# A change to a kernel

A Trainium2 kernel in Tile. Each change is traced through the code before it is run; then its result is given, and at the end why.

## The kernel

This version passes the check below. Parts that the changes do not touch are left out, as marked.

~~~python
from contextlib import ExitStack
import concourse.bass as bass
import concourse.tile as tile
from concourse import mybir
from concourse.masks import make_identity
from concourse._compat import with_exitstack
F32 = mybir.dt.float32
F16 = mybir.dt.float16
BF16 = mybir.dt.bfloat16
I32 = mybir.dt.int32
U32 = mybir.dt.uint32
AF = mybir.ActivationFunctionType
OP = mybir.AluOpType
AX = mybir.AxisListType
PSUM = bass.MemoryType.PSUM
DRAM = bass.MemoryType.DRAM
N = 625
D = 768
P = 128
TP = 125
NT = N // TP
NC = D // P
HALF = D // 2
NL = 3
GH = 4
GC = D // GH
NEXP = 8
FF = 4 * D
# ... lines 29 to 34 left out
def kernel_body(ctx: ExitStack, tc: tile.TileContext, a: dict, out: bass.AP):
    nc = tc.nc
    const = ctx.enter_context(tc.tile_pool(name="const", bufs=1))
    xpool = ctx.enter_context(tc.tile_pool(name="xpool", bufs=1))
    fms = ExitStack()
    small = ctx.enter_context(tc.tile_pool(name="small", bufs=4))
    dram = ctx.enter_context(tc.tile_pool(name="dram", bufs=1, space=DRAM))
    fm = fms.enter_context(tc.tile_pool(name="fm", bufs=1))
    wpool = fms.enter_context(tc.tile_pool(name="wpool", bufs=3))
    def big(name, home):
        return fm.tile([P, NC, N], F32, tag=f"big{home}", name=name)
    def big_sums(name, home):
        return big(name, home).rearrange("p k n -> p (k n)")[:, 0:12 * 2 * TP].rearrange("p (i k n) -> p i k n", i=4, k=3)
    def load_w(view, name):
        shape = list(view.shape)
        w = wpool.tile([P, NC * HALF], F32, tag="w", name=name)
        flat = w[:, : shape[1] * shape[2]]
        w3 = flat.rearrange("p (k c) -> p k c", k=shape[1])
        nc.sync.dma_start(w3, view)
        return w3
    def rows(w, c0, c1):
        return w[:, c0:c1].rearrange("(k p) c -> p k c", p=P)
# ... lines 57 to 60 left out
        n = vec.shape[-1]
        t = pool.tile([P, n], F32, tag=name, name=name)
        nc.gpsimd.dma_start(t, vec.partition_broadcast(P))
        return t
    def row_stats(src, name):
        st = small.tile([TP, 2, 6], F32, tag="st", name=f"st_{name}")
        for j in range(2):
            nc.vector.bn_stats(st[:, j, :], src[:, j * HALF:(j + 1) * HALF])
        mv = small.tile([TP, 2], F32, tag="mv", name=f"mv_{name}")
        nc.vector.bn_aggr(mv, st.rearrange("p a b -> p (a b)"))
        ve = small.tile([TP, 1], F32, tag="ve", name=f"ve_{name}")
        nc.vector.tensor_scalar_add(ve, mv[:, 1:2], 1e-5)
        rs = small.tile([TP, 1], F32, tag="rs", name=f"rs_{name}")
        nc.gpsimd.tensor_tensor(rs, ve, mhalf[0:TP, 0:1], OP.pow)
        return mv, rs
    def mm_cm(ps, w, rhs, nk, c0, k0=0, first=True, last=True):
        for k in range(nk):
            for lo, hi in ((0, BANK), (BANK, N)):
                nc.tensor.matmul(
                    ps[:, lo:hi], w[:, k, c0:c0 + P], rhs[:, k0 + k, lo:hi],
                    start=(first and k == 0), stop=(last and k == nk - 1),
                )
    ident = const.tile([P, P], F32, name="ident")
    make_identity(nc, ident)
    mhalf = const.tile([P, NC], F32, name="mhalf")
    nc.vector.memset(mhalf, -0.5)
    esb = ExitStack()
    adj = esb.enter_context(tc.tile_pool(name="adj", bufs=1))
    AT = adj.tile([TP, NT, N], F32, name="AT")
    pse_ = ExitStack()
    psb = pse_.enter_context(tc.tile_pool(name="psb", bufs=4, space=PSUM))
    psm = pse_.enter_context(tc.tile_pool(name="psm", bufs=2, space=PSUM))
    def b1(name):
        return psb.tile([P, BANK], F32, tag="b1", name=name)
    def mm(name):
        return psm.tile([P, 2 * BANK], F32, tag="mm", name=name)
    def blocks(ps):
        return ps[:, 0:NT * P].rearrange("p (t n) -> p t n", t=NT)[:, :, 0:TP]
    es = ExitStack()
    apool = es.enter_context(tc.tile_pool(name="apool", bufs=1, reuse_waits="tile"))
    maskb = apool.tile([TP, NT, N], BF16, name="maskb")
# ... lines 102 to 117 stand in the diff
    far = apool.tile([TP, NJ], F32, name="far")
    nc.gpsimd.iota(far, pattern=[[1, NJ]], base=0, channel_multiplier=0,
                   allow_small_or_imprecise_dtypes=True)
# ... lines 121 to 129 stand in the diff
    def blocks_of(j):
        mid = PER * j + 0.5 * PER
# ... lines 132 to 145 stand in the diff
        nc.vector.tensor_scalar(far, far, float(SPREAD), None, op0=OP.is_gt)
        far_s = small.tile([TP, 1], F32, tag="fs", name="far_s")
        nc.vector.tensor_reduce(far_s, far, AX.X, OP.add)
        ps = b1("psfar")
# ... lines 150 to 159 stand in the diff
        return os_
    def count(ps, b, os_, dst, j, first, last):
        od_ = ohp.tile([TP, TP], F16, tag="od", name=f"od{j}_{b}")
# ... lines 163 to 168 stand in the diff
        nc.vector.tensor_add(far, far, dst_all)
        for b in range(NT):
            ps = mm(f"far{b}")
            for j in range(NJ):
                count(ps, b, sources(j), far, j, j == 0, j == NJ - 1)
            nc.vector.tensor_add(A[:, b, :], A[:, b, :], ps[0:TP, 0:N])
    ab = {}
    def load_vectors(l):
        for s, nm in enumerate(("a_src", "a_dst")):
            ab[l, s] = apool.tile([P, D], F32, tag=f"ab{s}", name=f"ab{l}{s}", bufs=1)
            nc.gpsimd.dma_start(ab[l, s], a[f"L0_gnn_{nm}{l}"].rearrange("h c -> (h c)").partition_broadcast(P))
    brow = apool.tile([60, P], F32, name="brow")
    r0 = 0
    for nm in ("L0_gnn_b_ah", "L0_gnn_b0", "L0_gnn_b1", "L0_gnn_b2", "L0_ffn_W1_b", "L0_ffn_W2_b",
               "L0_ffn_ln1_w", "L0_ffn_ln1_b", "L0_ffn_ln2_w", "L0_ffn_ln2_b"):
        v = a[nm] if nm != "L0_ffn_W1_b" else a[nm][2 * D:3 * D]
        nc.gpsimd.dma_start(brow[r0:r0 + NC, :], v.rearrange("(c p) -> c p", p=P))
        r0 += NC
    bcol = const.tile([P, 60], F32, name="bcol")
    B_AH, B_G, B_V, B_W2, LN1W, LN1B, LN2W, LN2B = 0, 6, 24, 30, 36, 42, 48, 54
    b_proj = bcast_row(apool, a["L0_mix_b_proj"], "b_proj")
    AHEAD = 7
    due = {}
    def later(j, fn):
        due.setdefault(j, []).append(fn)
    def adjacency(b, ps):
        nc.vector.tensor_add(A[:, b, :], A[:, b, :], ps[0:TP, 0:N])
        nc.vector.tensor_scalar(maskb[:, b, :], A[:, b, :], 0.5, NEG, op0=OP.is_lt, op1=OP.mult)
        for s0, s1 in ((0, 3), (3, NT)):
            pt = b1(f"psA{b}_{s0}").rearrange("p (s n) -> p s n", s=4)
            for s in range(s0, s1):
                nc.tensor.transpose(pt[0:TP, s - s0, 0:TP], A[:, b, s * TP:(s + 1) * TP], ident[0:TP, 0:TP])
            nc.scalar.copy(AT[:, s0:s1, b * TP:(b + 1) * TP], pt[0:TP, 0:s1 - s0, 0:TP])
    cnt = {}
    def count_edges(j):
        os_ = sources(j)
        for b in blocks_of(j):
            if j == first_of[b]:
                cnt[b] = mm(f"cnt{b}")
            count(cnt[b], b, os_, dst_f, j, j == first_of[b], j == last_of[b])
# ... lines 209 to 217 stand in the diff
                nc.tensor.transpose(pt[:, c - c0, 0:TP], xn[:, c * P:(c + 1) * P], ident[0:TP, 0:TP])
            nc.scalar.copy(xnT[:, c0:c1, t * TP:(t + 1) * TP], pt[:, 0:c1 - c0, 0:TP])
    wa = const.tile([P, NC, 2 * NL * GH], F32, name="wa")
    wal = {}
    def load_fold(n):
        if n >= NL * NC:
            return
        l, k = divmod(n, NC)
        if k == 0:
            load_vectors(l)
        wal[n] = ohp.tile([P, D], F32, tag="wal", name=f"wal{n}", bufs=3)
        nc.sync.dma_start(wal[n], a[f"L0_gnn_W{l}"][k * P:(k + 1) * P, :])
    def fold_vectors(n):
        load_fold(n + 2)
        l, k = divmod(n, NC)
        for s in range(2):
            for h in range(GH):
                jk = ohp.tile([P, GC], F32, tag="jk", name=f"jk{n}{s}{h}", bufs=2)
                col = s * NL * GH + l * GH + h
                nc.vector.tensor_tensor_reduce(
                    jk, wal[n][:, h * GC:(h + 1) * GC], ab[l, s][:, h * GC:(h + 1) * GC],
                    1.0, 0.0, OP.mult, OP.add, wa[:, k, col:col + 1])
    HV = ((0, NH2), (NH2, N))
    def half_product(name, w, c0, hv):
        ps = b1(name)
        lo, hi = HV[hv]
        for k in range(NC):
            nc.tensor.matmul(ps[:, 0:hi - lo], w[:, k, c0:c0 + P], xnT[:, k, lo:hi],
# ... lines 246 to 256 stand in the diff
    wq = a["L0_mix_w_qkv"].rearrange("(k p) (s c) -> p k s c", p=P, s=3)
    mix = {}
    def mixer_slice(c, s, hv, j):
        if s == 0 and hv == 0:
            wt = wpool.tile([P, NC * HALF], F32, tag="w", name=f"wqkv{c}")
            w4 = wt.rearrange("p (s k c) -> p s k c", s=3, k=NC)
            for r in range(3):
                nc.sync.dma_start(w4[:, r], wq[:, :, r, c * P:(c + 1) * P])
            ss = small.tile([P, 2, 2, 2], F32, tag="ss", name=f"ss{c}")
            mix[c] = [w4, ss]
        w4, ss = mix[c][:2]
        lo, hi = HV[hv]
        ps = half_product(f"psq{c}_{s}{hv}", w4[:, s], 0, hv)
        if s == 2:
            later(j + AHEAD, lambda: nc.vector.tensor_mul(yT[:, c, lo:hi], ps, mix[c][4][:, lo:hi]))
            return
        if hv == 0:
            mix[c].append(mxp.tile([P, N], F32, tag="qk", name=f"qk{c}_{s}", bufs=3))
        v = mix[c][2 + s]
        nc.scalar.activation(v[:, lo:hi], ps, AF.Copy, accum_out=ss[:, 1, hv, s:s + 1])
        jq = mxp.tile([P, NH2], BF16, tag="jq", name=f"jq{c}_{s}{hv}", bufs=1)
        nc.scalar.activation(jq[:, 0:hi - lo], v[:, lo:hi], AF.Square, accum_out=ss[:, 0, hv, s:s + 1])
        if s == 1 and hv == 1:
            sx = small.tile([P, 2, 2], F32, tag="sx", name=f"sx{c}")
            rn = small.tile([P, 2], F32, tag="rn", name=f"rn{c}")
            sn = small.tile([P, 2], F32, tag="sn", name=f"sn{c}")
            di = small.tile([P, 1], F32, tag="di", name=f"di{c}")
            cq = small.tile([P, 1], F32, tag="cq", name=f"cq{c}")
            kk = mxp.tile([P, N], F32, tag="kk", name=f"kk{c}", bufs=2)
            mix[c].append(kk)
            def norms():
                nc.vector.tensor_add(sx, ss[:, :, 0, :], ss[:, :, 1, :])
                nc.gpsimd.tensor_tensor(rn, sx[:, 0, :], mhalf[:, 0:2], OP.pow)
                nc.scalar.activation(kk, v, AF.Square, scale=rn[:, 1:2])
            def factor():
                nc.vector.tensor_mul(sn, sx[:, 1, :], rn)
                nc.vector.tensor_scalar(di, sn[:, 0:1], sn[:, 1:2], float(N), op0=OP.mult, op1=OP.add)
                nc.vector.reciprocal(di, di)
                nc.vector.tensor_mul(cq, rn[:, 0:1], di)
                nc.vector.scalar_tensor_tensor(kk, mix[c][2], cq, kk, op0=OP.mult, op1=OP.mult)
            later(j + AHEAD, norms)
            later(j + AHEAD + 2, factor)
    NH = NL * GH
    asd = const.tile([TP, NT, 2 * NH], F32, name="asd")
    as02 = const.tile([TP, NT, NH], F32, name="as02")
    mx = const.tile([TP, NT, NH], F32, name="mx")
    row_d = dram.tile([2 * NH, N], F32, name="row_d")
    asT = apool.tile([2 * NH, N], F32, name="asT")
    def terms(hv):
        lo, hi = HV[hv]
        ps = b1(f"psas{hv}")
        for k in range(NC):
            nc.tensor.matmul(ps[0:2 * NH, 0:hi - lo], wa[:, k, :], x1T[:, k, lo:hi], start=(k == 0), stop=(k == NC - 1))
        nc.scalar.copy(asT[:, lo:hi], ps[0:2 * NH, 0:hi - lo])
    def node_terms():
        nc.gpsimd.dma_start(row_d, asT)
        ps = b1("psad")
        for t in range(NT):
            nc.tensor.transpose(ps[0:TP, t * 2 * NH:(t + 1) * 2 * NH], asT[:, t * TP:(t + 1) * TP],
                                ident[0:2 * NH, 0:2 * NH])
        nc.scalar.copy(asd.rearrange("p t h -> p (t h)"), ps[0:TP, 0:NT * 2 * NH])
        nc.scalar.mul(as02, asd[:, :, 0:NH], 0.2)
    def head_row(p, half):
        row = mxp.tile([TP, N], F32, tag="row", name=f"row{p}_{half}", bufs=3)
        nc.gpsimd.dma_start(row, row_d[p].partition_broadcast(TP))
        return row
    def head_max(p, row, blks):
# ... lines 324 to 330 stand in the diff
    def run_due(j):
        for t in sorted(due):
            if t <= j:
# ... lines 334 to 358 stand in the diff
                terms((j - 84) // 3)
            if j == 90:
                node_terms()
# ... lines 362 to 371 stand in the diff
    assert next(work, None) is None and p0 == NH
    def b_side(b11, b12, b21, b22, t1, t2, t3, t4):
        nc.vector.tensor_sub(t1, b11, b12)
        nc.vector.scalar_tensor_tensor(t2, t1, -1.0, b22, op0=OP.mult, op1=OP.subtract)
        nc.vector.tensor_sub(t3, b12, b22)
        nc.vector.tensor_add(t4, t2, b21)
    def column_sums(wp, t):
        b_side(wp[0][:, 0:3], wp[1][:, 0:3], wp[0][:, 3:6], wp[1][:, 3:6], *(t[:, i] for i in range(4)))
    def node_sums(src, sv):
        a11, a21, a12, a22 = (src[:, 3 * j:3 * j + 3, 2 * TP * i:2 * TP * (i + 1)] for j in range(2) for i in range(2))
        nc.vector.tensor_add(sv[:, 0], a21, a22)
        nc.vector.tensor_add(sv[:, 1], sv[:, 0], a11)
# ... lines 384 to 399 stand in the diff
    adn = asd[:, :, NH:2 * NH]
    nc.vector.tensor_add(mx, mx, adn)
    nc.vector.scalar_tensor_tensor(mx, mx, 0.2, mx, op0=OP.mult, op1=OP.max)
    r12 = const.tile([TP, NT, 2, NH], F32, name="r12")
    for t in range(NT):
# ... lines 405 to 425 stand in the diff
        for k in range(NC):
            nc.tensor.matmul(ps[0:TP, 0:HALF], src[:, k, t * TP:(t + 1) * TP], w[:, k, :],
                             start=(first and k == 0), stop=(last and k == NC - 1))
    def h_tile(u, t):
        home = h_homes.pop(0)
        h = gp.tile([TP, 2, GC + 1], F32, tag=f"h{home}", name=f"h{u}_{t}")
        nc.gpsimd.memset(h[:, :, GC:GC + 1], 1.0)
        hs[u, t] = (h, home)
        return h[:, :, 0:GC]
    def layer_h(l):
        w = [load_w(rows(a[f"L0_gnn_W{l}"], g * HALF, (g + 1) * HALF), f"wg{l}{g}") for g in range(2)]
        t23 = wpool.tile([P, NC * HALF], F32, tag="w", name=f"tg{l}").rearrange("p (i k c) -> p i k c", i=2, k=3)
        t4 = gp.tile([P, 3, HALF], F32, tag="t4", name=f"t4{l}")
        ts = (t1_x, t23[:, 0], t23[:, 1], t4)
        p1, al = [], []
        def two(x):
            return x.rearrange("p (a b) -> p a b", a=2)
        def product(ps, st, mv, first):
            for k in range(3):
                nc.tensor.matmul(ps, st(k), mv(k), start=(first and k == 0), stop=(k == 2), skip_group_check=True)
        def of_x(r, c, i):
            return lambda k: x1T[:, 3 * c + k, (2 * r + i) * TP:(2 * r + i + 1) * TP]
        def of_sums(s_, i):
            return lambda k: sums1[:, s_ - 2, k, i * TP:(i + 1) * TP]
        def of_w(r, g):
            return lambda k: w[g][:, 3 * r + k, :]
        def of_t(n):
            return lambda k: ts[n - 1][:, k, :]
        def left():
            b_side(w[0][:, 0:3], w[1][:, 0:3], w[0][:, 3:6], w[1][:, 3:6], *ts)
            for i in range(2):
                al.append(b1(f"alh{l}{i}")[0:TP, 0:HALF])
                product(al[i], of_x(0, 0, i), of_w(0, 0), True)
                p1.append(gp.tile([TP, HALF], F32, tag="p1", name=f"p1h{l}{i}", bufs=2))
                nc.scalar.copy(p1[i], al[i])
            for i in range(2):
                product(al[i], of_x(0, 1, i), of_w(1, 0), False)
                nc.scalar.copy(h_tile(2 * l, i), two(al[i]))
        def last():
            for g in range(2):
                ps = b1(f"psh{l}{g}")
                plain_block(ps, NT - 1, x1T, w[g])
                nc.scalar.copy(h_tile(2 * l + g, NT - 1), two(ps[0:TP, 0:HALF]))
        def rest(i):
            be, ga, de = (b1(f"{nm}h{l}{i}")[0:TP, 0:HALF] for nm in ("be", "ga", "de"))
# ... lines 471 to 474 left out
            nc.scalar.copy(c22, two(ga))
            product(de, of_sums(3, i), of_t(3), True)
            nc.vector.tensor_add(c22, c22, c12)
            nc.vector.tensor_sub(c22, two(de), c22)
            product(de, of_x(1, 1, i), of_t(4), False)
            nc.vector.tensor_sub(c21, two(de), c12)
            product(ga, of_sums(4, i), of_w(1, 1), False)
            nc.vector.tensor_add(c12, two(ga), c12)
        return left, last, lambda: rest(0), lambda: rest(1)
    def head_p(p):
        rb = gp.tile([TP, 2, N], F32, tag="rb", name=f"rb{p}", bufs=2)
        nc.gpsimd.dma_start(rb, rT_d[:, p, :].partition_broadcast(TP))
        pts = []
        for t in range(NT):
            u1 = gp.tile([TP, N], F32, tag="u1", name=f"u{p}_{t}", bufs=2)
            pt = gp.tile([TP, N], F32, tag="pt", name=f"pt{p}_{t}", bufs=10)
            nc.scalar.activation(u1, rb[:, 0, :], AF.Identity, bias=asd[:, t, p:p + 1])
            nc.vector.scalar_tensor_tensor(pt, rb[:, 1, :], as02[:, t, p:p + 1], u1, op0=OP.add, op1=OP.max)
            nc.scalar.activation(pt, pt, AF.Exp)
            nc.vector.scalar_tensor_tensor(pt, pt, 1.0, AT[:, t, :], op0=OP.min, op1=OP.mult)
            pts.append(pt)
        return pts
    def head_agg(p, pts, node):
        u, hd = divmod(p, 2)
        for i in range(NT):
            ps = b1(f"psg{p}_{i}")
            for s in range(NT):
                nc.tensor.matmul(ps[0:TP, 0:GC + 1], pts[s][:, i * TP:(i + 1) * TP], hs[u, s][0][:, hd, :],
                                 start=(s == 0), stop=(s == NT - 1))
            den = small.tile([TP, 1], F32, tag="den", name=f"den{p}_{i}")
            nc.vector.tensor_scalar_add(den, ps[0:TP, GC:GC + 1], 1e-16)
            nc.vector.reciprocal(den, den)
            nc.scalar.activation(node[i][:, hd * GC:(hd + 1) * GC], ps[0:TP, 0:GC], AF.Copy, scale=den)
    def unit_out(u, node):
        l, g = divmod(u, 2)
        if g == 0:
            nodeT[l] = big(f"nodeT{l}", (0, 2, 1)[l])
        for j in range(3):
            c = g * 3 + j
            ps = mm(f"psnt{u}_{j}")
            for i in range(NT):
                nc.tensor.transpose(blocks(ps)[:, i, :], node[i][:, j * P:(j + 1) * P], ident[0:TP, 0:TP])
# ... lines 517 to 524 stand in the diff
    for p in range(NH):
        u, hd = divmod(p, 2)
        if hd == 0:
            node = [gp.tile([TP, HALF], F32, tag="node", name=f"node{u}_{t}", bufs=7) for t in range(NT)]
        nxt = head_p(p + 1) if p + 1 < NH else None
        if p % GH == 0 and p // GH + 1 < NL:
            parts = layer_h(p // GH + 1)
        if p // GH + 1 < NL:
            parts[p % GH]()
        head_agg(p, pts, node)
        if hd == 1:
            unit_out(u, node)
            h_homes += [hs[u, t][1] for t in range(NT)]
        pts = nxt
    def row_products(name, pool, src, wp, s_, t, place, between=None):
        def st(blk, k, i):
            if blk[0] == "a":
                r, c = int(blk[1]) - 1, int(blk[2]) - 1
                return src[:, 3 * c + k, (2 * r + i) * TP:(2 * r + i + 1) * TP]
            return s_[:, int(blk[1]) - 1, k, i * TP:(i + 1) * TP]
        def mv(blk, k):
            if blk[0] == "b":
                return wp[int(blk[2]) - 1][:, 3 * (int(blk[1]) - 1) + k, :]
            return t[:, int(blk[1]) - 1, k, :]
        def product(ps, i, sa, sb, first):
            for k in range(3):
                nc.tensor.matmul(ps, st(sa, k, i), mv(sb, k), start=(first and k == 0), stop=(k == 2),
                                 skip_group_check=True)
        def tmp(nm, i):
            return pool.tile([TP, HALF], F32, tag=nm, name=f"{nm}{i}_{name}", bufs=2)
        def put(tg, ps):
            dst, base = place(*tg)
            nc.vector.tensor_add(dst, ps, base)
        al, p1, m1 = [], [], mm(f"m1_{name}")
        for i in range(2):
            al.append((b1(f"al_{name}") if i == 0 else m1)[0:TP, 0:HALF])
            product(al[i], i, "a11", "b11", True)
            p1.append(tmp("p1", i))
            nc.scalar.copy(p1[i], al[i])
        for i in range(2):
            product(al[i], i, "a12", "b21", False)
# ... lines 566 to 568 left out
        for i in range(2):
            if i == 0:
                be, ga, de = (b1(f"{nm}_{name}")[0:TP, 0:HALF] for nm in ("be", "ga", "de"))
            else:
                m2 = mm(f"m2_{name}")
                be, ga, de = m1[0:TP, BANK:BANK + HALF], m2[0:TP, 0:HALF], m2[0:TP, BANK:BANK + HALF]
# ... lines 575 to 579 left out
            nc.scalar.copy(p5, ga)
# ... lines 581 to 593 left out
    def w_out(l, g, pool=None):
        v = rows(a["L0_gnn_W_out"][l * D:(l + 1) * D, :], g * HALF, (g + 1) * HALF)
        if pool is None:
            return load_w(v, f"wout{g}_{l}")
        w = pool.tile([P, NC, HALF], F32, tag="wr", name=f"wout{g}_{l}", bufs=2)
# ... lines 599 to 605 left out
    wo.append([w_out(1, g, wop) for g in range(2)])
    acc = wop.tile([TP, NT, D], F32, name="acc")
    b_out = bcast_row(wop, a["L0_gnn_b_out"], "b_out")
    def fifth(ls):
        for g in range(2):
            ps = b1(f"pso{g}_{ls[0]}")
            for l in ls:
                plain_block(ps, NT - 1, nodeT[l], wo[l][g], l == ls[0], l == ls[-1])
            cs = slice(g * HALF, (g + 1) * HALF)
            nc.vector.tensor_add(acc[:, NT - 1, cs], ps[0:TP, 0:HALF], acc[:, NT - 1, cs] if ls[0] else b_out[0:TP, cs])
    sums = big_sums("sums", 3)
    for l in range(NL):
        tw = wop.tile([P, 4, 3, HALF], F32, tag="tw", name=f"tw{l}", bufs=1)
        column_sums(wo[l], tw)
        node_sums(nodeT[l], sums)
        if l == 1:
            wo.append([w_out(2, 0), w_out(2, 1)])
        def place(t, g, l=l):
            cs = slice(g * HALF, (g + 1) * HALF)
            return acc[:, t, cs], (acc[:, t, cs] if l else b_out[0:TP, cs])
        row_products(f"o{l}", wop, nodeT[l], wo[l], sums, tw, place, (lambda: fifth([0])) if l == 0 else None)
    def to_cm(src, dst, t, name):
        ps = mm(name)
        p6 = ps[:, 0:NC * P].rearrange("p (c n) -> p c n", c=NC)
        for c in range(NC):
            nc.tensor.transpose(p6[:, c, 0:TP], src[:, c * P:(c + 1) * P], ident[0:TP, 0:TP])
        nc.scalar.copy(dst[:, :, t * TP:(t + 1) * TP], p6[:, :, 0:TP])
    xlT = big("xlT", 0)
    def next_rows(t):
        nc.vector.scalar_tensor_tensor(xs[:, t, :], acc[:, t, :], 0.0, xs[:, t, :], op0=OP.max, op1=OP.add)
        mv, rs = row_stats(xs[:, t, :], f"l{t}")
        xl = wop.tile([TP, D], F32, tag="xl", name=f"xl{t}", bufs=4)
        nc.vector.tensor_scalar(xl, xs[:, t, :], mv[:, 0:1], rs, op0=OP.subtract, op1=OP.mult)
# ... lines 639 to 647 left out
    b_qk = bcast_row(fp, a["L0_ffn_W1_b"][0:2 * D], "b_qk")
# ... lines 649 to 654 left out
    qk = fp.tile([TP, NT, 2 * D], F32, name="qk_rows")
    scr = dram.tile([D, N], F32, name="scr")
    def sums_of_columns(name):
        return fp.tile([P, 4 * 3 * HALF], F32, tag="tv", name=name)
    def qk_rows(g):
        w = [load_w(rows(a["L0_ffn_W1_w"], (g + 2 * i) * HALF, (g + 2 * i + 1) * HALF), f"w1_{g + 2 * i}") for i in range(2)]
# ... lines 661 to 664 left out
        def place(t, i):
            cs = slice((g + 2 * i) * HALF, (g + 2 * i + 1) * HALF)
            return qk[:, t, cs], b_qk[0:TP, cs]
        def last_block():
            for i in range(2):
                ps = b1(f"psqk{g}{i}")
                plain_block(ps, NT - 1, xlT, w[i])
                dst, base = place(NT - 1, i)
                nc.vector.tensor_add(dst, ps[0:TP, 0:HALF], base)
        row_products(f"qk{g}", fp, xlT, w, sums, tw, place, last_block)
    prob = {}
    def scores(c):
        ps = b1(f"pss{c}")
        for t in range(NT):
            nc.tensor.matmul(ps[:, 0:P], qk[:, t, c * P:(c + 1) * P], qk[:, t, D + c * P:D + (c + 1) * P],
                             start=(t == 0), stop=(t == NT - 1))
        sc = prob[c] = fp.tile([P, P], F32, tag="sc", name=f"sc{c}", bufs=NC)
        nc.vector.scalar_tensor_tensor(sc, ps[:, 0:P], float(N) ** -0.5, hmask, op0=OP.mult, op1=OP.add)
        nm = small.tile([P, 1], F32, tag="nm", name=f"nm{c}")
        nc.vector.tensor_reduce(nm, sc, AX.X, OP.max, negate=True)
        sm = small.tile([P, 1], F32, tag="sm", name=f"sm{c}")
        nc.scalar.activation(sc, sc, AF.Exp, bias=nm, accum_out=sm)
        nc.vector.reciprocal(sm, sm)
        nc.vector.tensor_scalar_mul(sc, sc, sm)
    def turn(c):
        pt = b1(f"pst{c}")
        nc.tensor.transpose(pt[:, 0:P], prob[c], ident)
        scT = prob[c] = fp.tile([P, P], F32, tag="scT", name=f"scT{c}", bufs=NC)
        nc.scalar.copy(scT, pt[:, 0:P])
    def values(c):
        g, cc = divmod(c, 3)
        if cc == 0:
            wv[g] = load_w(rows(a["L0_ffn_W1_w"], 2 * D + g * HALF, 2 * D + (g + 1) * HALF), f"w1v{g}")
        ps = mm(f"psvt{c}")
        mm_cm(ps, wv[g], xlT, NC, cc * P)
        nc.scalar.activation(vT[:, c, :], ps[:, 0:N], AF.Identity, bias=bcol[:, B_V + c:B_V + c + 1])
    def weigh(c):
        po = mm(f"psoa{c}")
# ... lines 703 to 707 left out
    o2 = scr.rearrange("c n -> (c n)").rearrange("(n c) -> n c", c=D)
    o2T = big("o2T", 1)
    def back(t):
        orow = fp.tile([TP, D], F32, tag="rowt", name=f"orow{t}", bufs=3)
# ... lines 712 to 723 left out
    w2 = [load_w(rows(a["L0_ffn_W2_w"], 0, HALF), "w2_0")]
    orow = {}
    for c in range(NC):
# ... lines 727 to 730 left out
        if c == 3:
            w2.append(load_w(rows(a["L0_ffn_W2_w"], HALF, D), "w2_1"))
# ... lines 733 to 742 left out
    nc.vector.tensor_tensor(rww, rw, bcol[:, LN1W:LN1W + NC].to_broadcast([P, NC, NEXP]), OP.mult)
    r_sums = const.tile([1, 2, NEXP], F32, name="r_sums")
    ps = b1("psrs")
    for s in range(2):
        for k in range(NC):
            lhs, rhs = ((ones_col, rww), (bcol[:, LN1B + k:LN1B + k + 1], rw))[s]
# ... lines 749 to 751 left out
    def all_mean(v, n, name, bank=b1):
        ps = bank(f"psam_{name}")
# ... lines 754 to 757 left out
    def global_norm(stats, shift, wc, bc, ntot, name):
        mv = small.tile([P, 2], F32, tag="gmv", name=f"gmv_{name}")
        nc.vector.bn_aggr(mv, stats.rearrange("p a b -> p (a b)"))
        nc.vector.tensor_sub(mv[:, 0:1], mv[:, 0:1], shift)
        nc.vector.scalar_tensor_tensor(mv[:, 1:2], mv[:, 0:1], mv[:, 0:1], mv[:, 1:2], op0=OP.mult, op1=OP.add)
        am = all_mean(mv, 2, name)
        gv = small.tile([P, 1], F32, tag="gv", name=f"gv_{name}")
        nc.vector.scalar_tensor_tensor(gv, am[:, 0:1], am[:, 0:1], am[:, 1:2], op0=OP.mult, op1=OP.subtract)
        nc.vector.tensor_scalar(gv, gv, -ntot / (ntot - 1.0), 1e-12, op0=OP.mult, op1=OP.add)
        gr = small.tile([P, 1], F32, tag="gr", name=f"gr_{name}")
        nc.gpsimd.tensor_tensor(gr, gv, mhalf[:, 0:1], OP.pow)
# ... lines 769 to 771 left out
    def scale_bias(gm, gr, wc, bc, name):
        sc_ = small.tile([P, NC], F32, tag="gsc", name=f"gsc_{name}")
        nc.vector.tensor_scalar_mul(sc_, bcol[:, wc:wc + NC], gr)
        bi_ = small.tile([P, NC], F32, tag="gbi", name=f"gbi_{name}")
        nc.vector.tensor_scalar_mul(bi_, sc_, gm)
        nc.vector.tensor_sub(bi_, bcol[:, bc:bc + NC], bi_)
        return sc_, bi_
    hT = big("hT", 2)
# ... lines 780 to 782 left out
    for hv in range(2):
        lo, hi = HV[hv]
        for c in range(NC):
            if hv == 0 and c == 0:
                orow[NT - 1] = back(NT - 1)
            g, cc = divmod(c, 3)
            ps = b1(f"psw2{hv}{c}")
# ... lines 790 to 792 left out
            nc.vector.scalar_tensor_tensor(hT[:, c, lo:hi], ps[:, 0:hi - lo], bcol[:, B_W2 + c:B_W2 + c + 1],
                                           xlT[:, c, lo:hi], op0=OP.add, op1=OP.add)
            nc.vector.bn_stats(st1[:, hv, c, :], hT[:, c, lo:hi])
            if hv == 0 and c == 3:
                to_cm(orow[NT - 1], o2T, NT - 1, f"pso2{NT - 1}")
            if hv == 1:
# ... lines 799 to 803 left out
    gm, gr = global_norm(st1.rearrange("p a b c -> p (a b) c"), shift, LN1W, LN1B, float(N * D), "n1")
    ps_r = b1("psrt")
# ... lines 806 to 812 left out
    nc.vector.scalar_tensor_tensor(lg, r_sums[:, 0, :], ngm, ps_r[0:1, 0:NEXP], op0=OP.mult, op1=OP.add)
    nc.vector.scalar_tensor_tensor(lg, lg, gr[0:1], r_sums[:, 1, :], op0=OP.mult, op1=OP.add)
# ... lines 815 to 821 left out
    for c in range(NC):
        if c in (0, 1, 2, 5):
            nc.scalar.activation(x3[:, c, 0:N], hT[:, c, :], AF.Identity, bias=gbi[:, c:c + 1], scale=gsc[:, c:c + 1])
        else:
            nc.vector.tensor_scalar(x3[:, c, 0:N], hT[:, c, :], gsc[:, c:c + 1], gbi[:, c:c + 1],
                                    op0=OP.mult, op1=OP.add)
# ... lines 828 to 843 left out
    def seven(name, ws, b):
# ... lines 845 to 849 left out
        def bank(nm):
            return psq.tile([P, BANK], F32, tag="q", name=f"{nm}_{name}")
        def tmp(nm):
            return ep.tile([P, NH2], F32, tag=nm, name=f"{nm}_{name}", bufs=2)
# ... lines 854 to 856 left out
        nc.scalar.copy(p1, al[:, 0:NH2])
# ... lines 858 to 862 left out
        nc.scalar.copy(p5, ga[:, 0:NH2])
# ... lines 864 to 877 left out
    def fc_weights(k, f):
        fcw = a["L0_ffn_fc_w"][bass.ds(ex[k], 1), :, :].rearrange("e (k p) f -> p (e k) f", p=P)
        return load_quarters(f"wf{k}_{f}", lambda i, j: fcw[:, 3 * j:3 * j + 3, (f + HF * i) * P:(f + HF * i + 1) * P])
    w_next = fc_weights(0, 0)
    def gates():
# ... lines 883 to 891 left out
        ps = psq.tile([P, BANK], F32, tag="q", name="pstv")
# ... lines 893 to 896 left out
        for k in range(2):
# ... lines 898 to 901 left out
            nc.tensor.transpose(ps[:, 0:NF + NC], er, ident[0:NF + NC, 0:NF + NC])
            ec = mp.tile([P, NF + NC], F32, tag="ec", name=f"ec{k}", bufs=2)
            nc.vector.tensor_copy(ec, ps[:, 0:NF + NC])
            ebc.append(ec)
        pbias = mp.tile([P, NC], F32, name="pbias")
        nc.vector.tensor_scalar_mul(pbias, ebc[0][:, NF:], vals[:, 0:1])
        nc.vector.scalar_tensor_tensor(pbias, ebc[1][:, NF:], vals[:, 1:2], pbias, op0=OP.mult, op1=OP.add)
# ... lines 909 to 917 left out
    for k in range(2):
        prw = a["L0_ffn_proj_w"][bass.ds(ex[k], 1), :, :].rearrange("e (f p) c -> p (e f) c", p=P)
        for u0 in range(0, HF, GU):
            hb = []
            for f in range(u0, u0 + GU):
                w, w_next = w_next or fc_weights(k, f), None
                cs = seven(f"f{k}_{f}", [w], bx)
# ... lines 925 to 928 left out
                h = [ep.tile([P, NH2], F32, tag=f"h{q}", name=f"h{q}_{k}_{f}", bufs=GU + 2) for q in range(4)]
# ... lines 930 to 932 left out
                t = [ep.tile([P, NH2], F32, tag=f"t{q}", name=f"t{q}_{k}_{f}", bufs=GU + 2) for q in (1, 2, 4)]
                b_side(*h, t[0], t[1], h[1], t[2])
                hb.append(dict(zip(("11", "t3", "21", "22", "t1", "t2", "t4"), h + t)))
            bh = {q: (lambda i, q=q: hb[i][q]) for q in hb[0]}
            for c in range(3):
                ws = []
                for g in range(GU // 3):
                    f = u0 + 3 * g
                    ws.append(load_quarters(f"wp{k}_{u0}_{c}_{g}", lambda i, j: prw[:, f + HF * j:f + HF * j + 3, (c + 3 * i) * P:(c + 3 * i + 1) * P]))
                cs = seven(f"p{k}_{u0}_{c}", ws, bh)
                for q in range(4):
                    cc = c + 3 * (q // 2)
                    lo, hi = (0, NH2) if q % 2 == 0 else (NH2, N)
                    nc.vector.scalar_tensor_tensor(zT[:, cc, lo:hi], cs[q][:, 0:hi - lo], vals[:, k:k + 1],
                                                   zT[:, cc, lo:hi], op0=OP.mult, op1=OP.add)
                    if k == 1 and u0 + GU == HF:
                        nc.vector.bn_stats(st2[:, 2 * cc + q % 2, :], zT[:, cc, lo:hi])
                if k == 1 and u0 + GU == HF and c == 0:
                    shift = small.tile([P, 2], F32, tag="gmv", name="gmv_z")
                    nc.vector.bn_aggr(shift, st2[:, 0:2, :].rearrange("p a b -> p (a b)"))
                    shift = all_mean(shift, 2, "z", lambda nm: psq.tile([P, BANK], F32, tag="q", name=nm))[:, 0:1]
# ... lines 954 to 957 left out
    gm, gr = global_norm(st2, shift, LN2W, LN2B, float(N * D), "n2")
    gsc, gbi = scale_bias(gm, gr, LN2W, LN2B, "n2")
    for c in range(NC):
        if c % 2 == 0:
            nc.scalar.activation(zT[:, c, :], zT[:, c, :], AF.Identity, bias=gbi[:, c:c + 1],
                                 scale=gsc[:, c:c + 1])
        else:
            nc.vector.tensor_scalar(zT[:, c, :], zT[:, c, :], gsc[:, c:c + 1], gbi[:, c:c + 1],
                                    op0=OP.mult, op1=OP.add)
    for t in range(NT):
        ps = mm(f"psz{t}").rearrange("p (b n) -> p b n", b=2)
        for c in range(NC):
            nc.tensor.transpose(ps[0:TP, c // 3, (c % 3) * P:(c % 3 + 1) * P], zT[:, c, t * TP:(t + 1) * TP],
                                ident)
        ot = mp.tile([TP, D], F32, tag="fin", name=f"fin{t}", bufs=3)
        nc.vector.tensor_add(ot.rearrange("p (b n) -> p b n", b=2), ps[0:TP, :, 0:HALF],
                             xs[:, t, :].rearrange("p (b n) -> p b n", b=2))
        move_rows(nc.sync, out[t * TP:(t + 1) * TP, :], ot)
_INS = (
    ["x", "src", "dst", "L0_gnn_W_ah", "L0_gnn_b_ah"]
    + [f"L0_gnn_{n}{l}" for l in range(NL) for n in ("W", "a_src", "a_dst", "b")]
    + ["L0_gnn_W_out", "L0_gnn_b_out", "L0_mix_w_qkv", "L0_mix_w_proj", "L0_mix_b_proj"]
# ... lines 980 to 982 left out
def kernel(**inputs):
# ... lines 984 to 995 left out
    out = nc.dram_tensor("out_0_dram", (N, D), F32, kind="ExternalOutput").ap()
# ... lines 997 to 1000 left out
~~~

## The check

Each version is built for the chip and then run in the instruction-level simulator with its race detector on. The run must end, and the outputs must be finite and agree with the reference within bounds. A version can fail by a data race, a semaphore race, a deadlock, NaN or inf, wrong values, a read of memory that it has not written, or a refusal by the build. The simulator fills memory that was never written with NaN and refuses most reads of bytes that still belong to an earlier tile. Tile gives a tile its slot at its first write; tiles of one tag take their slots in the order in which the code first writes them, while other ready work may be reordered; a deadlock over slots is found when the kernel is built.

## Change 1, to the kernel above

~~~diff
--- before.py
+++ after.py
@@ -102,16 +102,23 @@
     ohp = es.enter_context(tc.tile_pool(name="ohp", bufs=6, reuse_waits="tile"))
     mxp = es.enter_context(tc.tile_pool(name="mxp", bufs=1, reuse_waits="tile"))
     NJ = EDGES // TP
+    NJ3 = NJ // 3
     SPREAD = 20
     idx_i = []
     for s, (name, eng) in enumerate((("src", nc.sync), ("dst", nc.scalar))):
-        v = a[name].rearrange("(j p) -> j p", p=TP)
-        idx_i.append([apool.tile([P, TP], I32, name=f"{name}_i0"), apool.tile([NJ - P, TP], I32, name=f"{name}_i1")])
-        eng.dma_start(idx_i[s][0], v[0:P])
-        eng.dma_start(idx_i[s][1], v[P:NJ])
+        idx_i.append(mxp.tile([TP, N], I32, tag="row", name=f"{name}_i", bufs=3)[0:NJ3, 0:3 * TP])
+        eng.dma_start(idx_i[s], a[name].rearrange("(q e) -> q e", q=NJ3))
     xs = xpool.tile([TP, NT, D], F32, name="xs")
-    for t in range(NT):
+    def load_x(t):
         move_rows(nc.scalar if t % 2 else nc.sync, xs[:, t, :], a["x"][t * TP:(t + 1) * TP, :])
+    wah = {}
+    def load_ah(g):
+        wah[g] = load_w(rows(a["L0_gnn_W_ah"], g * HALF, (g + 1) * HALF), f"wah{g}")
+    for t in range(3):
+        load_x(t)
+    load_ah(0)
+    for t in range(3, NT):
+        load_x(t)
     iota = apool.tile([TP, N], F16, name="iota")
     nc.gpsimd.iota(iota, pattern=[[1, N]], base=0, channel_multiplier=0,
                    allow_small_or_imprecise_dtypes=True)
@@ -121,9 +128,6 @@
     A = apool.tile([TP, NT, N], F32, name="A")
     ones_col = const.tile([P, 1], F32, name="ones_col")
     nc.vector.memset(ones_col, 1.0)
-    nc.scalar.activation(A.rearrange("p b n -> p (b n)"), ones_col[0:TP].to_broadcast([TP, NT * N]), AF.Copy, scale=0.0)
-    for b in range(NT):
-        nc.gpsimd.tensor_copy(A[:, b, b * TP:(b + 1) * TP], ident[0:TP, 0:TP])
     src_f = apool.tile([TP, NJ], F32, name="src_f")
     dst_f = apool.tile([TP, NJ], F32, name="dst_f")
     PER = N * TP / EDGES
@@ -132,14 +136,19 @@
         return [b for b in range(NT) if b * TP <= mid + SPREAD + 1 and (b + 1) * TP - 1 >= mid - SPREAD - 1]
     last_of = {b: max(j for j in range(NJ) if b in blocks_of(j)) for b in range(NT)}
     first_of = {b: min(j for j in range(NJ) if b in blocks_of(j)) for b in range(NT)}
+    def norm_rows(t):
+        mv, rs = row_stats(xs[:, t, :], f"x{t}")
+        xn = ohp.tile([TP, D], F32, tag="xn", name=f"xn{t}", bufs=3)
+        nc.vector.tensor_scalar(xn, xs[:, t, :], mv[:, 0:1], rs, op0=OP.subtract, op1=OP.mult)
+        return xn
     with tc.manual_schedule(engines={mybir.EngineType.DVE}):
         for s, (name, f) in enumerate((("src", src_f), ("dst", dst_f))):
+            rf = mxp.tile([P, N], F32, tag="kk", name=f"rf{s}", bufs=2)
+            nc.vector.tensor_copy(rf[0:NJ3, 0:3 * TP], idx_i[s])
             ps = b1(f"ps_{name}")
-            for r, n in enumerate((P, NJ - P)):
-                rf = apool.tile([P, TP], F32, tag="rf", name=f"rf{s}{r}", bufs=2)
-                nc.vector.tensor_copy(rf[0:n], idx_i[s][r])
-                nc.tensor.transpose(ps[0:TP, r * P:r * P + n], rf[0:n], ident[0:n, 0:n])
-            nc.vector.tensor_copy(f, ps[0:TP, 0:NJ])
+            for r in range(3):
+                nc.tensor.transpose(ps[0:TP, r * NJ3:(r + 1) * NJ3], rf[0:NJ3, r * TP:(r + 1) * TP], ident[0:NJ3, 0:NJ3])
+            nc.vector.tensor_copy(f.rearrange("p (q r) -> p r q", r=3), ps[0:TP, 0:NJ].rearrange("p (r q) -> p r q", r=3))
         nc.vector.scalar_tensor_tensor(far, far, -PER, dst_f, op0=OP.mult, op1=OP.add)
         nc.vector.tensor_scalar(far, far, -0.5 * PER, None, op0=OP.add)
         nc.vector.scalar_tensor_tensor(far, far, -1.0, far, op0=OP.mult, op1=OP.max)
@@ -150,10 +159,10 @@
         nc.tensor.matmul(ps[0:1, 0:1], far_s, ones_col[0:TP], start=True, stop=True)
         missed = apool.tile([1, 1], I32, name="missed")
         nc.vector.tensor_scalar(missed, ps[0:1, 0:1], 1.0, None, op0=OP.min)
+        xn = [norm_rows(t) for t in range(3)]
         dst_all = apool.tile([TP, NJ], F32, name="dst_all")
         nc.vector.tensor_copy(dst_all, dst_f)
         nc.vector.scalar_tensor_tensor(dst_f, far, -2.0 * N, dst_f, op0=OP.mult, op1=OP.add)
-        stats = [row_stats(xs[:, t, :], f"x{t}") for t in range(2)]
     def sources(j):
         os_ = ohp.tile([TP, N], F16, tag="os", name=f"os{j}")
         nc.vector.tensor_scalar(os_, iota, src_f[:, j:j + 1], None, op0=OP.is_equal)
@@ -163,6 +172,9 @@
         nc.vector.tensor_scalar(od_, iota[:, b * TP:(b + 1) * TP], dst[:, j:j + 1], None, op0=OP.is_equal)
         for lo, hi in ((0, BANK), (BANK, N)):
             nc.tensor.matmul(ps[0:TP, lo:hi], od_, os_[:, lo:hi], start=first, stop=last)
+    nc.scalar.activation(A.rearrange("p b n -> p (b n)"), ones_col[0:TP].to_broadcast([TP, NT * N]), AF.Copy, scale=0.0)
+    for b in range(NT):
+        nc.gpsimd.tensor_copy(A[:, b, b * TP:(b + 1) * TP], ident[0:TP, 0:TP])
     again = nc.values_load(missed[0:1, 0:1], min_val=0, max_val=1)
     with tc.If(again, preferred_fallthrough_block=False):
         nc.vector.tensor_scalar(far, far, 2.0 * N, -2.0 * N, op0=OP.mult, op1=OP.add)
@@ -209,9 +221,7 @@
             if j == last_of[b]:
                 later(j + AHEAD, lambda b=b: adjacency(b, cnt[b]))
     xnT = big("xnT", 0)
-    def first_rows(t, mv, rs):
-        xn = ohp.tile([TP, D], F32, tag="xn", name=f"xn{t}", bufs=2)
-        nc.vector.tensor_scalar(xn, xs[:, t, :], mv[:, 0:1], rs, op0=OP.subtract, op1=OP.mult)
+    def first_rows(t, xn):
         for c0, c1 in ((0, 4), (4, NC)):
             pt = b1(f"ptx{t}_{c0}").rearrange("p (c n) -> p c n", c=4)
             for c in range(c0, c1):
@@ -246,11 +256,8 @@
                              start=(k == 0), stop=(k == NC - 1))
         return ps[:, 0:hi - lo]
     x1T = big("x1T", 1)
-    wah = {}
     def x1_slice(c, hv):
         g, cc = divmod(c, 3)
-        if g not in wah:
-            wah[g] = load_w(rows(a["L0_gnn_W_ah"], g * HALF, (g + 1) * HALF), f"wah{g}")
         ps = half_product(f"psx1_{c}{hv}", wah[g], cc * P, hv)
         nc.scalar.activation(x1T[:, c, HV[hv][0]:HV[hv][1]], ps, AF.Relu, bias=bcol[:, B_AH + c:B_AH + c + 1])
     yT = big("yT", 2)
@@ -324,7 +331,7 @@
         for i in blks:
             jk = mxp.tile([TP, N], BF16, tag="jm", name=f"jm{p}_{i}", bufs=1)
             nc.vector.tensor_tensor_reduce(jk, row, maskb[:, i, :], 1.0, -3e38, OP.add, OP.max, mx[:, i, p:p + 1])
-    work = [(lambda j, c=c, hv=hv: x1_slice(c, hv)) for g in range(2) for hv in range(2) for c in range(3 * g, 3 * g + 3)]
+    work = [(lambda j, c=c, hv=hv: x1_slice(c, hv)) for hv in range(2) for c in range(NC)]
     work += [(lambda j, c=c, s=s, hv=hv: mixer_slice(c, s, hv, j))
              for c in range(NC) for s in range(3) for hv in range(2)]
     work = iter(work)
@@ -334,25 +341,27 @@
                 for fn in due.pop(t):
                     fn()
     with tc.manual_schedule(engines={mybir.EngineType.DVE}):
-        for t in range(NT - 1):
-            if t + 1 == len(stats):
-                stats.append(row_stats(xs[:, t + 1, :], f"x{t + 1}"))
-            first_rows(t, *stats[t])
+        for t in range(3):
+            first_rows(t, xn[t])
+        load_ah(1)
+        for i in range(3):
+            next(work)(0)
+        first_rows(3, norm_rows(3))
+        n_done = 3
         p0, rowt = 0, {}
         for j in range(NJ):
             count_edges(j)
             run_due(j)
             if j == 1:
-                first_rows(NT - 1, *stats[NT - 1])
+                first_rows(NT - 1, norm_rows(NT - 1))
                 pb = b1("pb")
                 nc.tensor.transpose(pb[:, 0:60], brow, ident[0:60, 0:60])
                 nc.scalar.copy(bcol, pb[:, 0:60])
                 load_fold(0)
                 load_fold(1)
-            if j >= 4 and j % 3 == 1:
-                w = next(work, None)
-                if w:
-                    w(j)
+            if n_done < 48 and j >= 2 + (n_done - 3) * 158 // 45:
+                next(work)(j)
+                n_done += 1
             if 10 <= j < 10 + 4 * NL * NC and j % 4 == 2:
                 fold_vectors((j - 10) // 4)
             if j in (84, 87):
@@ -362,10 +371,10 @@
             if 92 <= j < 92 + 4 * NT and j % 4 == 0:
                 t = (j - 92) // 4
                 nc.vector.tensor_add(xs[:, t, :], xs[:, t, :], b_proj[0:TP])
-            if j >= last_of[2] + AHEAD and (j - last_of[2] - AHEAD) % 4 == 0 and p0 < NH:
-                head_max(p0, rowt.pop(p0), range(3))
+            if j >= 97 and (j - 97) % 4 == 0 and p0 < NH:
+                head_max(p0, rowt.pop(p0), range(2))
                 p0 += 1
-            if j >= last_of[2] and len(rowt) < 3 and p0 + len(rowt) < NH:
+            if j >= 91 and len(rowt) < 3 and p0 + len(rowt) < NH:
                 p = p0 + len(rowt)
                 rowt[p] = head_row(p, 0)
         run_due(NJ + 100)
@@ -384,16 +393,7 @@
         nc.vector.tensor_add(sv[:, 2], a11, a21)
         nc.vector.tensor_add(sv[:, 3], sv[:, 1], a12)
     for p in range(NH):
-        head_max(p, head_row(p, 1), (3, 4))
-    for g in range(2):
-        w = load_w(rows(a["L0_mix_w_proj"], g * HALF, (g + 1) * HALF), f"wproj{g}")
-        for t in range(NT):
-            ps = b1(f"pspr{g}_{t}")
-            for k in range(NC):
-                nc.tensor.matmul(ps[0:TP, 0:HALF], yT[:, k, t * TP:(t + 1) * TP], w[:, k, :],
-                                 start=(k == 0), stop=(k == NC - 1))
-            xd = xs[:, t, g * HALF:(g + 1) * HALF]
-            nc.vector.tensor_add(xd, ps[0:TP, 0:HALF], xd)
+        head_max(p, head_row(p, 1), (2, 3, 4))
     es.close()
     gat = ExitStack()
     gp = gat.enter_context(tc.tile_pool(name="gp", bufs=1, reuse_waits="tile"))
@@ -405,21 +405,6 @@
         nc.vector.tensor_sub(r12[:, t, 0, :], adn[:, t, :], mx[:, t, :])
         nc.vector.scalar_tensor_tensor(r12[:, t, 1, :], adn[:, t, :], 0.2, mx[:, t, :],
                                        op0=OP.mult, op1=OP.subtract)
-    ps = mm("psrT")
-    for t in range(NT):
-        nc.tensor.transpose(blocks(ps)[0:2 * NH, t, :], r12[:, t, :, :].rearrange("p s h -> p (s h)"), ident[0:TP, 0:TP])
-    rT = gp.tile([2 * NH, N], F32, tag="u1", name="rT", bufs=2)
-    nc.vector.tensor_copy(rT.rearrange("p (t n) -> p t n", t=NT), blocks(ps)[0:2 * NH])
-    rT_d = dram.tile([2, NH, N], F32, name="rT_d")
-    nc.gpsimd.dma_start(rT_d.rearrange("s h n -> (s h) n"), rT)
-    big3 = big("sums1", 3).rearrange("p k n -> p (k n)")
-    sums1 = big3[:, 0:9 * 2 * TP].rearrange("p (i k n) -> p i k n", i=3, k=3)
-    t1_x = big3[:, 9 * 2 * TP:9 * 2 * TP + 3 * HALF].rearrange("p (k c) -> p k c", k=3)
-    q11, q21, q12, q22 = (x1T[:, 3 * j:3 * j + 3, 2 * TP * i:2 * TP * (i + 1)] for j in range(2) for i in range(2))
-    nc.vector.tensor_add(sums1[:, 1], q11, q21)
-    nc.vector.tensor_add(q21, q21, q22)
-    nc.vector.tensor_add(sums1[:, 0], q21, q11)
-    nc.vector.tensor_add(sums1[:, 2], sums1[:, 0], q12)
     hs, nodeT = {}, {}
     h_homes = list(range(15))
     def plain_block(ps, t, src, w, first=True, last=True):
@@ -517,8 +502,32 @@
             b = B_G + l * NC + c
             nc.scalar.activation(nodeT[l][:, c, :].rearrange("p (t n) -> p t n", t=NT), blocks(ps),
                                  AF.Relu, bias=bcol[:, b:b + 1])
+    for g in range(2):
+        w = load_w(rows(a["L0_mix_w_proj"], g * HALF, (g + 1) * HALF), f"wproj{g}")
+        for t in range(NT):
+            ps = b1(f"pspr{g}_{t}")
+            for k in range(NC):
+                nc.tensor.matmul(ps[0:TP, 0:HALF], yT[:, k, t * TP:(t + 1) * TP], w[:, k, :],
+                                 start=(k == 0), stop=(k == NC - 1))
+            xd = xs[:, t, g * HALF:(g + 1) * HALF]
+            nc.vector.tensor_add(xd, ps[0:TP, 0:HALF], xd)
+    big3 = big("sums1", 3).rearrange("p k n -> p (k n)")
+    sums1 = big3[:, 0:9 * 2 * TP].rearrange("p (i k n) -> p i k n", i=3, k=3)
+    t1_x = big3[:, 9 * 2 * TP:9 * 2 * TP + 3 * HALF].rearrange("p (k c) -> p k c", k=3)
+    q11, q21, q12, q22 = (x1T[:, 3 * j:3 * j + 3, 2 * TP * i:2 * TP * (i + 1)] for j in range(2) for i in range(2))
+    nc.vector.tensor_add(sums1[:, 1], q11, q21)
+    nc.vector.tensor_add(q21, q21, q22)
+    nc.vector.tensor_add(sums1[:, 0], q21, q11)
+    nc.vector.tensor_add(sums1[:, 2], sums1[:, 0], q12)
     parts = layer_h(0)
     parts[0]()
+    ps = mm("psrT")
+    for t in range(NT):
+        nc.tensor.transpose(blocks(ps)[0:2 * NH, t, :], r12[:, t, :, :].rearrange("p s h -> p (s h)"), ident[0:TP, 0:TP])
+    rT = gp.tile([2 * NH, N], F32, tag="u1", name="rT", bufs=2)
+    nc.vector.tensor_copy(rT.rearrange("p (t n) -> p t n", t=NT), blocks(ps)[0:2 * NH])
+    rT_d = dram.tile([2, NH, N], F32, name="rT_d")
+    nc.gpsimd.dma_start(rT_d.rearrange("s h n -> (s h) n"), rT)
     pts = head_p(0)
     for part in parts[1:]:
         part()
~~~

### Trace

1. The diff, hunk by hunk.
 - @@102: four index tiles in `apool` become two `mxp` tiles of tag "row" (`bufs=3`), sliced `[0:NJ3, 0:3*TP]`. `wah` loads move up, with `load_ah(0)` between the x rows.
 - @@121 and @@163: the fill of `A` and the diagonal copies move to just before the `tc.If`.
 - @@132: new `norm_rows`, tag "xn" 2 -> 3 buffers. The index conversion uses `rf` in tag "kk" and three transposes instead of two.
 - @@150 and @@209: `stats` is replaced by the list `xn`, and `first_rows` takes `xn`.
 - @@246: `x1_slice` no longer loads `wah`.
 - @@324: the work order is now hv outer, c inner.
 - @@334: three work items are issued before the j loop, and the pacing becomes `j >= 2 + (n_done - 3) * 158 // 45`.
 - @@362: `head_max` covers blocks 0 and 1 from j = 97, rows load from j = 91.
 - @@384, @@405, @@517: the second `head_max` loop covers (2, 3, 4). The projection, `sums1`/`t1_x` and `rT` move past `es.close()`, `rT` after `parts[0]()`.

2. Index layout. Before, `v[j, p]` is edge 125j + p, so f[p, j] is that edge. Now `idx[q, e]` is edge 375q + e. With e = 125r + p, the transpose puts it at `ps[p, r*NJ3 + q]`, and the view `"p (q r) -> p r q"` writes f[p, 3q + r]. Column 3q + r holds edge 125(3q + r) + p, as before. Both sides of the copy have shape [125, 3, NJ3]. This needs 3 to divide NJ. `EDGES` is in an omitted line. The old split `NJ - P` only shows NJ above 128, so divisibility stays open.

3. Operands of that conversion. The transpose input `rf[0:NJ3, r*TP:(r+1)*TP]` is [NJ3, 125] F32 in SBUF with `ident[0:NJ3, 0:NJ3]`. The output occupies NJ columns of one bank. Each transpose may clear the bank's written bits, but the Trainium skill's PSUM page says that only bits are cleared and data stays, and nothing accumulates here. The closing line is `ps[0:TP, 0:NJ]`, whose three parts were all written.

4. Slots of "row" and "kk". Order in "row": src_i, dst_i, then row0_0 at j = 91. The last reads of the index tiles are the two `tensor_copy` calls to `rf`, long before. Order in "kk": rf0, rf1, kk0. Sizes are equal or smaller ([.., 625] of 4 bytes), so neither tag grows. Closed.

5. Space. The third "xn" buffer adds 768 * 4 = 3072 bytes. Removed from `apool`: four index tiles and two `rf` buffers, 500 bytes each, 3000 raw or 3072 when rounded up to 512. The growth is 0 to 72 bytes, small enough to drop.

6. `A`. The ACT fill comes first, then the Pool diagonal copies, both before the `tc.If` whose body adds to `A`, and before the first `adjacency`. The copies read `ident` in SBUF, legal for Pool. Tile tracks both. Closed by the position of the two statements.

7. `xn` rotation. xn0..xn2 fill three slots. `first_rows(0..2)` read them, then `norm_rows(3)` takes xn0's slot after its transposes, and `norm_rows(4)` at j = 1 takes xn1's. No reader of an old tile is left behind. No cycle.

8. Do the early products have their matrix inputs? The three calls are `next(work)(0)` with the new list, that is c = 0, 1, 2 at hv = 0. Each calls `half_product(..., wah[0], cc * P, 0)`. `wah[0]` was loaded by `load_ah(0)`. The moving operand is `xnT[:, k, 0:NH2]`. `first_rows(0..2)` write columns 0 to 374. `NH2` is omitted, but it splits 625 in two parts held in tiles of width NH2, about 313, which fits. The matrix side is supplied.

9. Does the early activation have its bias? `x1_slice` ends with `nc.scalar.activation(x1T[:, c, ...], ps, AF.Relu, bias=bcol[:, B_AH + c:B_AH + c + 1])`, with B_AH = 0, so it reads `bcol` columns 0, 1 and 2. `bcol = const.tile([P, 60], F32, name="bcol")` only names the tile. Its writer is `nc.scalar.copy(bcol, pb[:, 0:60])` inside `if j == 1:`, after `for j in range(NJ)` has begun. The three calls stand before that loop.

10. Could something else write `bcol` earlier? From its declaration to the loop the code is printed or in the diff. `brow` is filled by DMA, yet it reaches `bcol` only through the transpose into `pb` at j = 1. No other write appears. Could the scheduler place the copy first? The read is traced before the write, so the tracked relation is write-after-read and holds the copy behind the three activations. Manual scheduling covers only DVE, and both instructions are on ACT in any case. In the version before, the first item ran at j = 4, after the copy at j = 1. The move took the reads ahead of their producer. The first access to the tile is therefore a read with no slot or data behind it.

11. Later pacing. n_done = 3 runs at j >= 2, after j = 1. n_done = 6, the first hv = 1 item, runs at j >= 2 + 474//45 = 12, after `first_rows(4)`. n_done = 11 runs at 2 + 1264//45 = 30, before `terms` at 84. n_done = 47 runs at 2 + 6952//45 = 156, so the final assert wants NJ >= 157, again resting on the omitted `EDGES`.

12. `head_max` over blocks 0 and 1. With NJ near 160, PER is about 3.9 and block 1 ends near mid = 270, j about 68. Its adjacency is due about 75, before 97. `row_d` is written at j = 90, and rows load at 91, 92 and 93, so `rowt.pop(0)` at 97 finds its row. The second loop's (2, 3, 4) completes the five blocks.

13. Moved tail. `yT` is in home 2, which `nodeT[1]` reuses only after unit 1, past the projection. `x1T` is altered in place after `terms` has read it. `rT` takes a "u1" slot before `head_p(0)` and `rT_d` is written before `head_p` reads it. `r12` is in `const` and written before `rT`. Closed.

14. Weighing. The `bcol` read of step 9 is certain on every schedule and is met before the loop. Divisibility of NJ and the assert are only open questions. The Trainium skill does not say how an unwritten tile read is reported. NaN passing through the bias would be a later form of the same fault; the first event is the read itself. The forecast is a failure by reading `bcol` before anything has written it.

Verdict before the run: it reads memory that it has not written, or goes out of bounds (chance of passing: 4 in 100).

### Result

The version read memory that it had not written, or went out of bounds.

~~~text
RuntimeError: Attempt to read data for sbuf tensor bcol_5182 (id: 1691) accessed memory that's uninitialized
~~~

## Trying a fix

Steps 9 and 10 found it: bcol_5182 is `bcol`, read by the three `next(work)(0)` activations before its only writer at j == 1. The `pb` transpose and copy must precede those calls; `brow` and `ident` are already written, and all later readers remain covered.

~~~diff
--- before.py
+++ after.py
@@ -345,4 +345,7 @@
             first_rows(t, xn[t])
         load_ah(1)
+        pb = b1("pb")
+        nc.tensor.transpose(pb[:, 0:60], brow, ident[0:60, 0:60])
+        nc.scalar.copy(bcol, pb[:, 0:60])
         for i in range(3):
             next(work)(0)
@@ -355,7 +358,4 @@
             if j == 1:
                 first_rows(NT - 1, norm_rows(NT - 1))
-                pb = b1("pb")
-                nc.tensor.transpose(pb[:, 0:60], brow, ident[0:60, 0:60])
-                nc.scalar.copy(bcol, pb[:, 0:60])
                 load_fold(0)
                 load_fold(1)
~~~

All 60 columns of `bcol` are written once, before the first Relu, so Tile orders the activations behind the copy. The tile `pb` takes one of four "b1" banks and is released by that copy; no DVE work is involved and no space is added. The remaining risk is a second fault hidden behind the early stop, in the moved projection, the pacing or the index conversion, which rests on the left-out `EDGES`. A pass is likely. Chance of passing: 85 in 100.

The patched version passed the check.

The run confirms that the build and the whole check pass once the copy precedes the early calls; the patched version was not run on a chip. The patch cures the fault, adding the order that the bias reads need. It keeps all three early calls and gives up only the late place of the `pb` transpose and copy, which now wait for the `brow` loads before the edge loop.

## Why change 1 failed

The rule, from the message and the check's text, is that what an activation reads as its bias must be written before it is read; the order comes from the code. Before the change the pacing protected these lines, since no work item ran until after the trip that filled the bias columns. A chip would be harmed (not run): the early activations would add whatever bytes SBUF held to the first part of three slices of `x1T`, and the later copy does not redo them.

The trace in hindsight. The forecast of the failure was right, and by the real cause. Step 9 decided it and step 10 closed the escape through another writer or a reordered copy; both hold. Steps 2 and 11 left the divisibility of NJ by 3 and the final assert open because `EDGES` is not printed; the patched version keeps those lines and passes, which settles both for these inputs. Step 8 estimated `NH2`, and step 12 assumed NJ near 160, both resting on left-out lines. Step 1 is wrong in one detail: only the projection moves past `es.close()`; `rT` and `sums1`/`t1_x` already stood after it and only move further down, which does not touch the forecast. The run of the patched version showed no second fault.

To carry over. When work items are moved ahead of a loop, list every operand they read, bias columns included, and find each one's first writer in trace order; a write inside an early trip of that loop now comes too late.
